# A change to a kernel

A Trainium2 kernel in Tile for eight cores. Each change is traced through the code before it is run; then its result is given, and at the end why.

## The inputs

From the reference program:

~~~python
kernel_name = 'mk_prb_d1_jaxref_r8_286d53'
~~~

The reference program's inputs, by name, type and shape, before any split over the cores:

~~~text
L0_attn_hidden_states: bfloat16 [2, 1024, 256]
L0_attn_Wq: bfloat16 [256, 2048]
L0_attn_Wk: bfloat16 [256, 512]
L0_attn_Wv: bfloat16 [256, 512]
L0_attn_Wo: bfloat16 [2048, 256]
L0_ffn_Wg: bfloat16 [256, 8]
L0_ffn_w1: bfloat16 [8, 256, 1024]
L0_ffn_w2: bfloat16 [8, 1024, 256]
~~~

## The kernel

This version passes the check below.

~~~python
import numpy as np
from concourse import mybir
import concourse.bass as bass
F32 = mybir.dt.float32
BF = mybir.dt.bfloat16
F16 = mybir.dt.float16
I32 = mybir.dt.int32
U32 = mybir.dt.uint32
AF = mybir.ActivationFunctionType
ALU = mybir.AluOpType
AX = mybir.AxisListType
GROUP = [list(range(8))]
EPS = 1e-5
def input_shard_spec():
    e8 = ("core_a", "core_b", "hbm")
    kv = ("core_b", "hbm")
    return {
        "L0_attn_Wq": (None, kv),
        "L0_attn_Wk": (None, kv),
        "L0_attn_Wv": (None, kv),
        "L0_attn_Wo": (kv, None),
        "L0_ffn_w1": (e8, None, None),
        "L0_ffn_w2": (e8, None, None),
    }
def _tables():
    d, n = 128, 1024
    inv = (1.0 / np.float32(10000.0) ** (np.arange(0, d, 2, dtype=np.float32) / np.float32(d))).astype(np.float32)
    f = np.arange(n, dtype=np.float32)[:, None] * inv[None, :]
    c, s = np.cos(f).T, np.sin(f).T
    cos = np.concatenate([c, c], 0).astype(np.float16)
    sin = np.concatenate([-s, s], 0).astype(np.float16)
    return cos, sin
def kernel(tc, ins, outs):
    nc = tc.nc
    x = ins["L0_attn_hidden_states"]
    xf = x.rearrange("b t d -> (b t) d")
    wq_d, wk_d, wv_d, wo_d = (ins["L0_attn_W" + s] for s in "qkvo")
    wg_d, w1_d, w2_d = ins["L0_ffn_Wg"], ins["L0_ffn_w1"], ins["L0_ffn_w2"]
    out = outs[0]
    cos_np, sin_np = _tables()
    cos_d = nc.inline_tensor(cos_np, name="rope_cos")
    sin_d = nc.inline_tensor(sin_np, name="rope_sin")
    pid_s = nc.sync.partition_id()
    pid_v = nc.vector.partition_id()
    nc.scalar.preload_act_table_set("natural_log_exp_and_others")
    with tc.sbuf_pool(name="sb", bufs=1) as sb, tc.sbuf_pool(name="wk", bufs=2) as wkp, \
         tc.psum_pool(name="ps", bufs=2) as ps, tc.tile_pool(name="dr", bufs=1, space=bass.MemoryType.DRAM) as dr:
        FTAG, MB = ("m", 2), 2
        def psS():
            return ps.tile([128, 512], F32, name="S", tag="S", bufs=2)
        def psM(cols=512, dt=F32):
            return ps.tile([128, cols], dt, name="m", tag="m", bufs=MB)
        def psF():
            return ps.tile([128, 512], F32, name=FTAG[0], tag=FTAG[0], bufs=FTAG[1])
        def psG(cols=512, dt=F32):
            return ps.tile([128, cols], dt, name="g", tag="g", bufs=2)
        def psS16(cols, dt):
            return ps.tile([128, cols], dt, name="S", tag="S", bufs=2)
        def psY(cols=258, dt=F32):
            return ps.tile([128, cols], dt, name="y", tag="y", bufs=2)
        xb = sb.tile([128, 8, 256], BF, name="xb")
        xo = sb.tile([128, 2, 256], BF, name="xo")
        xbd = lambda g: xf[bass.ds((pid_s // 4) * 1024 + g * 512, 512), :].rearrange("(n p) d -> p n d", p=128)
        nc.sync.dma_start(out=xb[:, 0:4, :], in_=xbd(0))
        nc.sync.dma_start(out=xo[:], in_=xf[bass.ds(pid_s * 256, 256), :].rearrange("(n p) d -> p n d", p=128))
        nc.sync.dma_start(out=xb[:, 4:8, :], in_=xbd(1))
        wk = sb.tile([128, 2, 128], BF, name="wk")
        nc.scalar.dma_start(out=wk[:], in_=wk_d.rearrange("(k p) e -> p k e", p=128))
        wg = sb.tile([128, 2, 8], BF, name="wg")
        nc.scalar.dma_start(out=wg[:], in_=wg_d.rearrange("(k p) e -> p k e", p=128))
        wq = sb.tile([128, 2, 512], BF, name="wq")
        nc.sync.dma_start(out=wq[:], in_=wq_d.rearrange("(k p) e -> p k e", p=128))
        cos = sb.tile([128, 1024], F16, name="cos")
        sin = sb.tile([128, 1024], F16, name="sin")
        nc.sync.dma_start(out=cos[:], in_=cos_d[:])
        nc.sync.dma_start(out=sin[:], in_=sin_d[:])
        wv = sb.tile([128, 2, 128], BF, name="wv")
        nc.sync.dma_start(out=wv[:], in_=wv_d.rearrange("(k p) e -> p k e", p=128))
        w1 = sb.tile([128, 2, 1024], BF, name="w1")
        w2 = sb.tile([128, 8, 256], BF, name="w2")
        wo = sb.tile([128, 4, 256], BF, name="wo")
        xfin = sb.tile([128, 2, 256], BF, name="xfin")
        xt = x.rearrange("b (c s a) d -> s c a b d", c=8, s=8)
        def late_loads():
            for i in range(2):
                nc.sync.dma_start(out=moe_d[i * 1024:(i + 1) * 1024, :].rearrange("(p n) d -> p (n d)", p=128), in_=zero[:])
            nc.sync.dma_start(out=wo[:], in_=wo_d.rearrange("(k p) f -> p k f", p=128))
            nc.sync.dma_start(out=w1[:], in_=w1_d[0].rearrange("(k p) f -> p k f", p=128))
            nc.sync.dma_start(out=w2[:], in_=w2_d[0].rearrange("(k p) f -> p k f", p=128))
            for c in range(8):
                nc.sync.dma_start(out=xfin[c * 16:(c + 1) * 16], in_=xt[bass.ds(pid_s, 1), c].rearrange("s a b d -> (s a) b d"))
        epst = sb.tile([128, 1], F32, name="epst")
        nc.gpsimd.memset(epst[:], EPS)
        ident = sb.tile([128, 128], BF, name="ident")
        identh = sb.tile([128, 128], F16, name="identh")
        identf = sb.tile([128, 128], F32, name="identf")
        caus = sb.tile([128, 128], BF, name="caus")
        tri = sb.tile([128, 128], BF, name="tri")
        ones = sb.tile([128, 128], BF, name="ones")
        twos = sb.tile([128, 1], BF, name="twos")
        iota_r = sb.tile([128, 128], BF, name="iota_r")
        nc.gpsimd.memset(ones[:], 1.0)
        nc.gpsimd.memset(twos[:], 2.0)
        for t, op in ((ident, ALU.is_equal), (identh, ALU.is_equal), (identf, ALU.is_equal), (caus, ALU.is_ge), (tri, ALU.is_gt)):
            nc.gpsimd.affine_select(t[:], ones[:], pattern=[[1, 128]], compare_op=op, fill=0.0, base=0, channel_multiplier=-1)
        nc.gpsimd.iota(iota_r[:], pattern=[[1, 128]], base=0, channel_multiplier=0, allow_small_or_imprecise_dtypes=True)
        cst = sb.tile([128, 16, 6], BF, name="cst")
        lo_i = sb.tile([128, 3, 16], I32, name="lo_i")
        nc.gpsimd.memset(cst[:], 0.0)
        nc.gpsimd.iota(cst[:, :, 0], pattern=[[128, 16]], base=-4096, channel_multiplier=0, allow_small_or_imprecise_dtypes=True)
        nc.gpsimd.iota(cst[:, :, 1], pattern=[[1, 2], [32, 8]], base=0, channel_multiplier=0, allow_small_or_imprecise_dtypes=True)
        nc.gpsimd.iota(cst[:, :, 2], pattern=[[0, 16]], base=0, channel_multiplier=1, allow_small_or_imprecise_dtypes=True)
        nc.gpsimd.iota(lo_i[:, 0], pattern=[[0, 16]], base=0, channel_multiplier=1)
        nc.vector.tensor_single_scalar(lo_i[:, 1], lo_i[:, 0], 4, ALU.arith_shift_right)
        nc.vector.tensor_single_scalar(lo_i[:, 2], lo_i[:, 0], 15, ALU.bitwise_and)
        nc.vector.tensor_scalar(cst[:, :, 3], lo_i[:, 1], 256.0, -4096.0, ALU.mult, ALU.add)
        nc.vector.tensor_scalar(cst[:, :, 5], lo_i[:, 2], 2.0, None, ALU.mult)
        tieb = sb.tile([128, 8], F32, name="tieb")
        nc.gpsimd.iota(tieb[:], pattern=[[1, 8]], base=0, channel_multiplier=0, allow_small_or_imprecise_dtypes=True)
        iota5 = sb.tile([128, 5], BF, name="iota5")
        nc.gpsimd.iota(iota5[:], pattern=[[1, 5]], base=0, channel_multiplier=0, allow_small_or_imprecise_dtypes=True)
        zero = sb.tile([128, 2048], BF, name="zero")
        nc.gpsimd.memset(zero[:].bitcast(F32), 0.0)
        moe_d = dr.tile([2048, 256], BF, name="moe_d")
        xg = sb.tile([128, 5, 256], BF, name="xg")
        nc.gpsimd.memset(xg[:].bitcast(F32), 0.0)
        z16 = sb.tile([128, 16], F32, name="z16")
        nc.gpsimd.memset(z16[:], 0.0)
        vx = sb.tile([128, 8, 129], BF, name="vx")
        nc.gpsimd.memset(vx[:, :, 128:129], 2.0)
        def after(later, earlier, why):
            tc.add_manual_dep(later.ins, earlier.ins.name, mybir.DependencyInfo(mybir.DependencyClass.NoSync, mybir.DependencyReason.DATA), reason=why)
        def exchange(dst, src, stream, **pat):
            with tc.collective(replica_groups=GROUP, shared_outs=[dst], sems=1, stream=stream) as cc:
                n = cc.remote_dma_broadcast_einops(dst, src, remote_sem=cc.sems[0], **pat)
                return cc.wait_inc(cc.sems[0], n, acquire=[dst])
        def layer_stats(src, n, tag):
            st = sb.tile([128, n, 6], F32, name="st" + tag)
            mv = sb.tile([128, n, 2], F32, name="mv" + tag)
            for i in range(n):
                nc.vector.bn_stats(st[:, i, :], src[:, i, :])
            for i in range(n):
                nc.vector.bn_aggr(mv[:, i, :], st[:, i, :])
            rs = sb.tile([128, n], F32, name="rs" + tag)
            nc.scalar.activation(rs[:], mv[:, :, 1], AF.Ln, bias=epst[:])
            nc.scalar.activation(rs[:], rs[:], AF.Exp, scale=-0.5)
            return mv, rs
        def normalise(dst, src, mv, rs, n, tag, on_act):
            nb = sb.tile([128, n], F32, name="nb" + tag)
            nc.vector.scalar_tensor_tensor(nb[:], mv[:, :, 0], -1.0, rs[:], ALU.mult, ALU.mult)
            for i in range(n):
                if i in on_act:
                    nc.scalar.activation(dst[:, i, :], src[:, i, :], AF.Identity, scale=rs[:, i:i + 1], bias=nb[:, i:i + 1])
                else:
                    nc.vector.tensor_scalar(dst[:, i, :], src[:, i, :], mv[:, i, 0:1], rs[:, i:i + 1], ALU.subtract, ALU.mult)
        def transpose_to(dst, src, t0, ntiles, evac, idt, dt, pst):
            for k in range(2):
                p = pst(1024, dt)
                for i in range(ntiles):
                    nc.tensor.transpose(p[:, i * 128:(i + 1) * 128], src[:, t0 + i, k * 128:(k + 1) * 128], idt[:])
                evac(dst[:, k, t0 * 128:(t0 + ntiles) * 128], p[:, 0:ntiles * 128])
        warm = psY(512)
        for i in range(11):
            nc.tensor.matmul(warm[:], lhsT=ident[:], rhs=ones[:].unsqueeze(1).broadcast_to([128, 4, 128]), start=True, stop=True)
        xn = sb.tile([128, 8, 256], F16, name="xn")
        xnT = sb.tile([128, 2, 1024], F16, name="xnT")
        ek = sb.tile([128, 1024], BF, name="ek")
        l1 = sb.tile([128, 1024], F32, name="l1", tag="l1")
        kb = sb.tile([128, 1024], F16, name="kb")
        ksw = sb.tile([128, 1024], F16, name="ksw")
        kw = sb.tile([128, 1024], F16, name="kw")
        krot = sb.tile([128, 1024], F16, name="krot")
        G = sb.tile([128, 8, 128], F32, name="G", tag="G")
        Gf = G[:].rearrange("p c t -> p (c t)")
        qrot = sb.tile([128, 8, 4, 128], F16, name="qrot")
        eq = sb.tile([128, 8, 4, 128], BF, name="eq")
        qt = sb.tile([128, 8, 4, 128], BF, name="qt")
        rls = sb.tile([128, 8, 4], F32, name="rls")
        rz = sb.tile([128, 40], F32, name="rz")
        rzq = rz[:, 0:32].rearrange("p (c h) -> p c h", c=8)
        rzk = rz[:, 32:40]
        vg = sb.tile([128, 8, 128], BF, name="vg")
        Gm = sb.tile([128, 8], F32, name="Gm")
        D = sb.tile([128, 8, 128], F32, name="D")
        Ep = sb.tile([128, 8, 128], BF, name="Ep")
        En = sb.tile([128, 8, 128], BF, name="En")
        Fd = sb.tile([128, 7], F32, name="Fd")
        Fc = sb.tile([128, 7], F32, name="Fc")
        kt = sb.tile([128, 1024], BF, name="kt")
        ktT = sb.tile([128, 8, 128], BF, name="ktT")
        v3 = lambda a: a.rearrange("p (c t) -> p c t", c=4)
        def proj(p, w, g):
            for k in range(2):
                nc.tensor.matmul(p[:], lhsT=w(k), rhs=xnT[:, k, g * 512:(g + 1) * 512], start=k == 0, stop=k == 1)
        def ln_group(g):
            mvb, rsb = layer_stats(xb[:, g * 4:g * 4 + 4], 4, "b%d" % g)
            normalise(xn[:, g * 4:g * 4 + 4], xb[:, g * 4:g * 4 + 4], mvb, rsb, 4, "b%d" % g, () if g else (1,))
            transpose_to(xnT, xn, g * 4, 4, nc.scalar.copy, identh, F16, psS16)
        def k_group(g):
            ts = slice(g * 512, (g + 1) * 512)
            kp = psY(512)
            proj(kp, lambda k: wk[:, k, :], g)
            nc.vector.tensor_copy(kb[:, ts], kp[:])
            nc.scalar.activation(ek[:, ts], kp[:], AF.Exp)
            nc.sync.dma_start(out=ksw[0:64, ts], in_=kb[64:128, ts])
            nc.sync.dma_start(out=ksw[64:128, ts], in_=kb[0:64, ts])
            nc.scalar.activation(l1[:, ts], ek[:, ts], AF.Ln, bias=1.0)
            nc.vector.tensor_tensor_scan(Gf[:, ts], kp[:], l1[:, ts], 0.0 if g == 0 else Gf[:, 511:512], ALU.add, ALU.subtract)
        def k_rope(g):
            ts = slice(g * 512, (g + 1) * 512)
            (nc.gpsimd if g else nc.vector).tensor_mul(kw[:, ts], kb[:, ts], cos[:, ts])
            nc.vector.tensor_mul(ksw[:, ts], ksw[:, ts], sin[:, ts])
            nc.vector.tensor_add(krot[:, ts], kw[:, ts], ksw[:, ts])
        qbt = {}
        def q_group(g):
            c4 = slice(g * 4, g * 4 + 4)
            ts = slice(g * 512, (g + 1) * 512)
            qbt[g] = qb = sb.tile([128, 4, 512], F16, name="qb%d" % g)
            for hp in range(2):
                qc = wkp.tile([128, 2, 512], F16, name="qc")
                qsw = wkp.tile([128, 2, 512], F16, name="qsw")
                hs = slice(hp * 2, hp * 2 + 2)
                for j in range(2):
                    h = hp * 2 + j
                    qp = psS() if hp else psM()
                    proj(qp, lambda k: wq[:, k, h * 128:(h + 1) * 128], g)
                    nc.scalar.copy(qb[:, h, :], qp[:])
                nc.sync.dma_start(out=qsw[0:64], in_=qb[64:128, hs])
                nc.sync.dma_start(out=qsw[64:128], in_=qb[0:64, hs])
                cs2 = cos[:, ts].unsqueeze(1).broadcast_to([128, 2, 512])
                sn2 = sin[:, ts].unsqueeze(1).broadcast_to([128, 2, 512])
                nc.gpsimd.tensor_mul(qc[:], qb[:, hs], cs2)
                nc.vector.tensor_mul(qsw[:], qsw[:], sn2)
                qo = qrot[:, c4, hs, :].rearrange("p c h t -> p h c t")
                h4 = lambda a: a[:].rearrange("p h (c t) -> p h c t", c=4)
                nc.vector.tensor_add(qo, h4(qc), h4(qsw))
        def v_group(g):
            c4 = slice(g * 4, g * 4 + 4)
            vp = psG()
            for c in range(4):
                for k in range(2):
                    nc.tensor.matmul(vp[:, c * 128:(c + 1) * 128], lhsT=xnT[:, k, (g * 4 + c) * 128:(g * 4 + c + 1) * 128], rhs=wv[:, k, :], start=k == 0, stop=k == 1)
            nc.scalar.copy(vx[:, c4, 0:128], v3(vp[:]))
        def features(g):
            c4 = slice(g * 4, g * 4 + 4)
            ts = slice(g * 512, (g + 1) * 512)
            mp = psG(512)
            for c in range(4):
                nc.tensor.matmul(mp[:, 256 + c:257 + c], lhsT=ek[:, (g * 4 + c) * 128:(g * 4 + c + 1) * 128], rhs=ones[:, 0:1], start=True, stop=True)
            nc.vector.reciprocal(rzk[:, c4], mp[:, 256:260])
            nc.gpsimd.tensor_mul(vg[:, c4], vx[:, c4, 0:128], rzk[:, c4].unsqueeze(2).broadcast_to([128, 4, 128]))
            nc.vector.tensor_copy(Gm[:, c4], G[:, c4, 63])
            nc.gpsimd.tensor_sub(D[:, c4], G[:, c4], Gm[:, c4].unsqueeze(2).broadcast_to([128, 4, 128]))
            nc.scalar.activation(En[:, c4], D[:, c4], AF.Exp, scale=-1.0 / 16)
            nc.vector.tensor_mul(kt[:, ts], ek[:, ts], En[:, c4].rearrange("p c t -> p (c t)"))
            p = mp[:, 0:256].bitcast(BF)
            for c in range(4):
                nc.tensor.transpose(p[:, c * 128:(c + 1) * 128], kt[:, (g * 4 + c) * 128:(g * 4 + c + 1) * 128], ident[:])
            nc.scalar.copy(ktT[:, c4].rearrange("p c d -> p (c d)"), p)
            nc.scalar.activation(Ep[:, c4], D[:, c4], AF.Exp, scale=1.0 / 16)
            for h in range(4):
                nc.scalar.activation(eq[:, c4, h, :], v3(qbt[g][:, h, :]), AF.Exp)
            f = slice(0, 3) if g == 0 else slice(3, 7)
            f1 = slice(f.start + 1, f.stop + 1)
            nc.vector.tensor_sub(Fd[:, f], Gm[:, f1], Gm[:, f])
            nc.scalar.activation(Fc[:, f], Fd[:, f], AF.Exp, scale=1.0 / 16)
            for c in range(4):
                nc.gpsimd.tensor_mul(qt[:, g * 4 + c], eq[:, g * 4 + c], Ep[:, g * 4 + c].unsqueeze(1).broadcast_to([128, 4, 128]))
                for h in range(4):
                    nc.tensor.matmul(mp[:, 260 + c * 4 + h:261 + c * 4 + h], lhsT=eq[:, g * 4 + c, h, :], rhs=twos[:], start=True, stop=True)
            nc.vector.reciprocal(rzq[:, c4].rearrange("p c h -> p (c h)"), mp[:, 260:276])
        lgs = {}
        oh_t = [None]
        def logits():
            mvo, rso = layer_stats(xo, 2, "o")
            xoT = sb.tile([128, 2, 256], BF, name="xoT")
            p = psG(512, BF)
            for k in range(2):
                for n in range(2):
                    nc.tensor.transpose(p[:, k * 256 + n * 128:k * 256 + n * 128 + 128], xo[:, n, k * 128:(k + 1) * 128], ident[:])
            nc.vector.tensor_copy(xoT[:].rearrange("p k t -> p (k t)"), p[:])
            lg = psG(256)
            for n in range(2):
                for k in range(2):
                    nc.tensor.matmul(lg[:, n * 8:n * 8 + 8], lhsT=xoT[:, k, n * 128:(n + 1) * 128], rhs=wg[:, k, 0:8], start=k == 0, stop=k == 1)
            for k in range(2):
                nc.tensor.matmul(lg[:, 16:24], lhsT=ones[:], rhs=wg[:, k, 0:8], start=k == 0, stop=k == 1)
            lgm = sb.tile([128, 2, 8], F32, name="lgm")
            cs = sb.tile([128, 8], F32, name="cs")
            nc.vector.tensor_copy(cs[:], lg[:, 16:24])
            tmp8 = sb.tile([128, 2, 8], F32, name="tmp8")
            for n in range(2):
                nc.vector.scalar_tensor_tensor(tmp8[:, n, :], cs[:], mvo[:, n, 0:1], lg[:, n * 8:n * 8 + 8], ALU.mult, ALU.subtract)
                nc.vector.tensor_scalar(tmp8[:, n, :], tmp8[:, n, :], rso[:, n:n + 1], -1.0, ALU.mult, ALU.mult)
                nc.vector.scalar_tensor_tensor(lgm[:, n, :], tieb[:], -2.0 ** -22, tmp8[:, n, :], ALU.mult, ALU.add)
            lgT = sb.tile([16, 128], F32, name="lgT")
            pt = lg[:, 128:256]
            nc.tensor.transpose(pt[0:16, :], lgm[:].rearrange("p n e -> p (n e)"), identf[:])
            nc.vector.tensor_copy(lgT[:], pt[0:16, :])
            lgs[0] = LGT = sb.tile([16, 8, 128], F32, name="LGT")
            exchange(LGT[:], lgT[:], "lg", repeat="R p t -> S p R t")
        idx = sb.tile([128, 10], U32, name="idx")
        def route():
            LGT = lgs[0]
            rp = psM(256)
            for r in range(8):
                nc.tensor.transpose(rp[:, r * 16:r * 16 + 16], LGT[:, r, :], identf[0:16, 0:16])
            LG = sb.tile([128, 16, 8], F32, name="LG")
            nc.vector.tensor_copy(LG[:].rearrange("p t e -> p (t e)"), rp[:, 0:128])
            m1 = sb.tile([128, 16], F32, name="m1")
            nc.vector.reduce_max(m1[:], LG[:], axis=AX.X)
            eqm = sb.tile([128, 16, 8], F32, name="eqm")
            nc.vector.tensor_tensor(eqm[:], LG[:], m1[:].unsqueeze(2).broadcast_to([128, 16, 8]), ALU.is_equal)
            L2 = sb.tile([128, 16, 8], F32, name="L2")
            nc.vector.scalar_tensor_tensor(L2[:], eqm[:], -1e30, LG[:], ALU.mult, ALU.add)
            m2 = sb.tile([128, 16], F32, name="m2")
            nc.vector.reduce_max(m2[:], L2[:], axis=AX.X)
            sel = sb.tile([128, 16], BF, name="sel")
            nc.vector.tensor_tensor(sel[:], LG[:, :, bass.ds(pid_v, 1)].rearrange("p t e -> p (t e)"), m2[:], ALU.is_ge)
            nc.tensor.matmul(rp[:, 128:144], lhsT=tri[:], rhs=sel[:], start=True, stop=True)
            nc.tensor.matmul(rp[:, 144:160], lhsT=ones[:], rhs=sel[:], start=True, stop=True)
            tot = sb.tile([128, 16], F32, name="tot")
            nc.vector.tensor_copy(tot[:], rp[:, 144:160])
            inc = sb.tile([128, 16], F32, name="inc")
            nc.vector.tensor_tensor_scan(inc[:], tot[:], z16[:], 4096.0, ALU.add, ALU.add)
            pos = sb.tile([128, 16], F32, name="pos")
            nc.vector.tensor_sub(pos[:], inc[:], tot[:])
            nc.vector.tensor_add(pos[:], pos[:], rp[:, 128:144])
            posi = sb.tile([128, 16], I32, name="posi")
            nc.vector.scalar_tensor_tensor(posi[:], sel[:], -4096.0, pos[:], ALU.mult, ALU.add)
            rgi = sb.tile([128, 2, 16], I32, name="rgi")
            nc.vector.tensor_single_scalar(rgi[:, 0], posi[:], 127, ALU.bitwise_and)
            nc.vector.tensor_single_scalar(rgi[:, 1], posi[:], 7, ALU.arith_shift_right)
            rg = sb.tile([128, 2, 16], F32, name="rg")
            nc.vector.tensor_copy(rg[:], rgi[:])
            gm = sb.tile([128, 16, 5], BF, name="gm")
            nc.vector.tensor_tensor(gm[:], iota5[:].unsqueeze(1).broadcast_to([128, 16, 5]),
                                    rg[:, 1].unsqueeze(2).broadcast_to([128, 16, 5]), ALU.is_equal)
            oh_t[0] = oh = sb.tile([128, 16, 128], BF, name="oh")
            for n in range(16):
                nc.vector.tensor_scalar(oh[:, n, :], iota_r[:], rg[:, 0, n:n + 1], None, ALU.is_equal)
            Rr = sb.tile([128, 16, 6, 5], BF, name="Rr")
            nc.vector.tensor_tensor(Rr[:], gm[:].unsqueeze(2).broadcast_to([128, 16, 6, 5]),
                                    cst[:].unsqueeze(3).broadcast_to([128, 16, 6, 5]), ALU.mult)
            ip = rp[:, 160:170]
            for n in range(16):
                for k in range(3):
                    nc.tensor.matmul(ip, lhsT=oh[:, n, :], rhs=Rr[:, n, 2 * k:2 * k + 2, :].rearrange("p a b -> p (a b)"), start=n == 0 and k == 0, stop=n == 15 and k == 2)
            nc.vector.tensor_scalar_add(idx[:], ip, 4096.0)
            for s in range(5):
                nc.gpsimd.indirect_dma_start(out=xg[:, s, :], out_offset=None, in_=xf, in_offset=bass.IndirectOffsetOnAxis(ap=idx[:, s:s + 1], axis=0), oob_is_err=False)
        part = sb.tile([128, 8, 256], BF, name="part")
        Sp = sb.tile([128, 8, 128], BF, name="Sp")
        gnt, ynt = {}, {}
        Tc = [None]
        def states(g):
            U = psG()
            n = 4 if g == 0 else 3
            for c in range(n):
                nc.tensor.matmul(U[:, c * 128:(c + 1) * 128], lhsT=ktT[:, g * 4 + c, :], rhs=vg[:, g * 4 + c, :], start=True, stop=True)
            for c in range(g * 4, g * 4 + n):
                u = U[:, (c % 4) * 128:(c % 4 + 1) * 128]
                T = wkp.tile([128, 128], F32, name="T")
                if c == 0:
                    nc.vector.tensor_copy(T[:], u)
                else:
                    nc.vector.scalar_tensor_tensor(T[:], Tc[0][:], Fc[:, c - 1:c], u, ALU.mult, ALU.add)
                if c == 4:
                    nc.scalar.activation(Sp[:, c], Tc[0][:], AF.Copy, scale=Fc[:, c - 1:c])
                if c != 3:
                    nc.scalar.activation(Sp[:, c + 1], T[:], AF.Copy, scale=Fc[:, c:c + 1])
                Tc[0] = T
        def gla(c):
            qc = qt[:, c].rearrange("p h t -> p (h t)")
            a = psG()
            nc.tensor.matmul(a[:], lhsT=kt[:, c * 128:(c + 1) * 128], rhs=qc, start=True, stop=True)
            Am = wkp.tile([128, 4, 128], BF, name="Am")
            nc.vector.scalar_tensor_tensor(Am[:], a[:].rearrange("p (h t) -> p h t", h=4), rzk[:, c:c + 1], caus[:].unsqueeze(1).broadcast_to([128, 4, 128]), ALU.mult, ALU.mult)
            go = psG()
            for h in range(4):
                nc.tensor.matmul(go[:, h * 128:(h + 1) * 128], lhsT=Am[:, h, :], rhs=vx[:, c, 0:128], start=True, stop=c == 0)
                if c > 0:
                    nc.tensor.matmul(go[:, h * 128:(h + 1) * 128], lhsT=qt[:, c, h, :], rhs=Sp[:, c], start=False, stop=True)
            gnt[c] = gn = wkp.tile([128, 4, 128], BF, name="gn", bufs=4)
            nc.vector.tensor_mul(gn[:], go[:].rearrange("p (h d) -> p h d", h=4), rzq[:, c].unsqueeze(2).broadcast_to([128, 4, 128]))
        def soft(c):
            PT = wkp.tile([128, 8, 512], BF, name="PT")
            qr = qrot[:, c].rearrange("p h t -> p (h t)")
            for i in [c] + list(range(c)):
                s = psS()
                nc.tensor.matmul(s[:], lhsT=krot[:, i * 128:(i + 1) * 128], rhs=qr, start=True, stop=True)
                nc.scalar.activation(PT[:, i, :], s[:], AF.Exp, scale=128 ** -0.5)
                if i == c:
                    nc.gpsimd.affine_select(PT[:, c, :], PT[:, c, :], pattern=[[0, 4], [1, 128]], compare_op=ALU.is_ge, fill=0.0, base=0, channel_multiplier=-1)
            ynt[c] = yn = wkp.tile([128, 4, 128], BF, name="yn", bufs=3)
            for hp in range(2):
                y = psY()
                for j in range(2):
                    h = hp * 2 + j
                    order = [0, c] + list(range(1, c)) if c else [0]
                    for n, i in enumerate(order):
                        nc.tensor.matmul(y[:, j * 129:j * 129 + 129], lhsT=PT[:, i, h * 128:(h + 1) * 128], rhs=vx[:, i, :], start=n == 0, stop=n == c)
                y2 = y[:].rearrange("p (b d) -> p b d", b=2)
                rl = rls[:, c, hp * 2:hp * 2 + 2]
                nc.vector.reciprocal(rl, y2[:, :, 128])
                nc.vector.tensor_mul(yn[:, hp * 2:hp * 2 + 2], y2[:, :, 0:128], rl.unsqueeze(2).broadcast_to([128, 2, 128]))
        def fin(c):
            of = psF()
            o, w = of[:, 0:256].bitcast(BF), of[:, 256:512]
            f4 = lambda t: t[:].rearrange("p h d -> p (h d)")
            on = ynt[c]
            (nc.vector if c > 5 else nc.gpsimd).tensor_add(f4(on), f4(on), f4(gnt[c]))
            for h in range(4):
                nc.tensor.transpose(o[:, h * 128:(h + 1) * 128], on[:, h, :], ident[:])
            oT = wkp.tile([128, 4, 128], BF, name="oT")
            nc.scalar.copy(oT[:].rearrange("p h t -> p (h t)"), o)
            for h in range(4):
                nc.tensor.matmul(w, lhsT=oT[:, h, :], rhs=wo[:, h, :], start=h == 0, stop=h == 3)
            nc.scalar.copy(part[:, c, :], w)
        hT = sb.tile([128, 8, 640], BF, name="hT")
        def moe_in():
            mvg, rsg = layer_stats(xg, 5, "g")
            xgn = sb.tile([128, 5, 256], F16, name="xgn")
            normalise(xgn, xg, mvg, rsg, 5, "g", (1, 4))
            xgT = sb.tile([128, 2, 640], F16, name="xgT")
            transpose_to(xgT, xgn, 0, 5, nc.scalar.copy, identh, F16, psM)
            gl = psM(40)
            for s in range(5):
                for k in range(2):
                    nc.tensor.matmul(gl[:, s * 8:s * 8 + 8], lhsT=xgT[:, k, s * 128:(s + 1) * 128], rhs=wg[:, k, 0:8], start=k == 0, stop=k == 1)
            gl3 = gl[:, 0:40].rearrange("p (s e) -> p s e", s=5)
            gx = sb.tile([128, 5], F32, name="gx")
            nc.vector.reduce_max(gx[:], gl3, axis=AX.X)
            ge = sb.tile([128, 5, 8], F32, name="ge")
            nc.vector.tensor_sub(ge[:], gl3, gx[:].unsqueeze(2).broadcast_to([128, 5, 8]))
            nc.scalar.activation(ge[:], ge[:], AF.Exp)
            gs = sb.tile([128, 5], F32, name="gs")
            nc.vector.reduce_sum(gs[:], ge[:], axis=AX.X)
            nc.vector.reciprocal(gs[:], gs[:])
            gate = sb.tile([128, 5], F32, name="gate")
            nc.vector.tensor_mul(gate[:], gs[:], ge[:, :, bass.ds(pid_v, 1)].rearrange("p s e -> p (s e)"))
            return xgT, gate
        def moe_up(xgT, f0):
            for f in range(f0, f0 + 4):
                s = psM(512)
                for k in range(2):
                    nc.tensor.matmul(s[:], lhsT=w1[:, k, f * 128:(f + 1) * 128], rhs=xgT[:, k, 0:512], start=k == 0, stop=k == 1)
                if f % 2:
                    nc.vector.tensor_scalar_max(hT[:, f, 0:512], s[:], 0.0)
                else:
                    nc.scalar.activation(hT[:, f, 0:512], s[:], AF.Relu)
            s = psM(512)
            for f in range(4):
                for k in range(2):
                    nc.tensor.matmul(s[:, f * 128:(f + 1) * 128], lhsT=w1[:, k, (f0 + f) * 128:(f0 + f + 1) * 128], rhs=xgT[:, k, 512:640], start=k == 0, stop=k == 1)
            nc.vector.tensor_scalar_max(hT[:, f0:f0 + 4, 512:640], s[:].rearrange("p (f t) -> p f t", f=4), 0.0)
        eo = sb.tile([128, 5, 256], BF, name="eo")
        scat = []
        def moe_down(gate, s0, n):
            e = psM(512)
            for s in range(s0, s0 + n):
                o = e[:, (s - s0) * 256:(s - s0 + 1) * 256]
                for f in range(8):
                    nc.tensor.matmul(o, lhsT=hT[:, f, s * 128:(s + 1) * 128], rhs=w2[:, f, :], start=f == 0, stop=f == 7)
                nc.scalar.activation(eo[:, s, :], o, AF.Copy, scale=gate[:, s:s + 1])
                d = nc.gpsimd.indirect_dma_start(out=moe_d[:, :], out_offset=bass.IndirectOffsetOnAxis(ap=idx[:, 5 + s:6 + s], axis=0), in_=eo[:, s, :], in_offset=None, oob_is_err=False)
                for b in scat:
                    tc.declare_no_dep(d.ins, b.ins, reason="distinct rows")
                scat.append(d)
        mo = sb.tile([128, 8, 512], BF, name="mo")
        pin = sb.tile([128, 8, 256], BF, name="pin", tag="G")
        t4 = sb.tile([128, 4, 512], BF, name="t4", tag="l1")
        acc = sb.tile([128, 512], BF, name="acc")
        f2 = sb.tile([128, 2, 2, 256], BF, name="f2")
        res = sb.tile([128, 512], BF, name="res")
        res2 = sb.tile([32, 514], BF, name="res2")
        pin2 = sb.tile([128, 2, 256], BF, name="pin2")
        selb = sb.tile([128, 2, 48], BF, name="selb")
        nc.gpsimd.memset(selb[:], 0.0)
        for b in range(2):
            with nc.allow_low_precision("zeros and ones"):
                nc.vector.reduce_sum(selb[:, b, 16:32], ident[:, b * 64:b * 64 + 64].rearrange("p (j a) -> p a j", j=4), axis=AX.X)
        fint = sb.tile([128, 8, 514], BF, name="fint")
        def send(c0, n):
            if (c0, n) == (6, 2):
                return exchange(pin2[:], part[:, c0:c0 + n, :], "part%d" % c0, rearrange="R (S a) c f -> S (R a) c f")
            r = slice(c0 * 16, (c0 + n) * 16)
            exchange(pin[r], part[:, c0:c0 + n, :], "part%d" % c0, rearrange="R (S a) c f -> S (c a) R f")
        def moe_sum():
            nc.vector.tensor_add(t4[:], mo[:, 0:4], mo[:, 4:8])
            nc.vector.tensor_add(t4[:, 0:2], t4[:, 0:2], t4[:, 2:4])
            nc.vector.tensor_add(t4[:, 0], t4[:, 0], t4[:, 1])
            nc.vector.tensor_add(acc[:], t4[:, 0], xfin[:].rearrange("p b d -> p (b d)"))
        def finish(c0, n):
            r = slice(c0 * 16, (c0 + n) * 16)
            last = (c0, n) == (6, 2)
            rs = res2[:] if last else res[r]
            if last:
                p = psM(512)
                for b in range(2):
                    o = p[0:16 * n, b * 256:(b + 1) * 256]
                    nc.tensor.matmul(o, lhsT=ident[:, c0 * 16:(c0 + n) * 16], rhs=acc[:, b * 256:(b + 1) * 256], start=True, stop=False)
                    for c in range(n):
                        nc.tensor.matmul(o, lhsT=selb[:, b, 16 - 16 * c:48 - 16 * c], rhs=pin2[:, c, :], start=False, stop=c == n - 1)
                    (nc.vector.tensor_copy if b else nc.scalar.copy)(rs[:, b * 256:(b + 1) * 256], o)
            else:
                p4 = pin[r].rearrange("p (b j) f -> p b j f", b=2)
                nc.vector.tensor_add(f2[r], p4[:, :, 0:2], p4[:, :, 2:4])
                nc.vector.tensor_add(f2[r, :, 0], f2[r, :, 0], f2[r, :, 1])
                nc.vector.tensor_add(rs.rearrange("p (b f) -> p b f", b=2), acc[r].rearrange("p (b f) -> p b f", b=2), f2[r, :, 0])
            w = 514 if last else 512
            fv = fint[:, c0:c0 + n, 0:w]
            exchange(fv, rs[:, 0:w], "res%d" % c0, repeat="R (c a) f -> S (R a) c f", sizes=dict(c=n))
            for b in range(2):
                o5 = out[b].rearrange("(c p) d -> p c d", p=128)
                (nc.sync if b == 0 else nc.scalar).dma_start(out=o5[:, c0:c0 + n, :], in_=fv[:, :, b * 256:(b + 1) * 256])
        bad = sb.tile([128, 1], BF, name="bad")
        def checks():
            ok = sb.tile([128, 88], F32, name="ok")
            d2 = D[:, :, 0:128:127].rearrange("p c t -> p t c")
            ok2 = ok[:, 72:88].rearrange("p (t c) -> p t c", t=2)
            for o, v, lo, hi in ((ok[:, 0:32], rls[:].rearrange("p c h -> p (c h)"), 1e-34, 1e32), (ok[:, 32:72], rz[:], 1e-10, 1e10), (ok2, d2, -288.0, 288.0)):
                nc.vector.tensor_single_scalar(o, v, lo, ALU.is_ge)
                nc.vector.scalar_tensor_tensor(o, v, hi, o, ALU.is_le, ALU.mult)
            okm = sb.tile([128, 1], F32, name="okm")
            nc.vector.tensor_reduce(okm[:], ok[:], axis=AX.X, op=ALU.min)
            nc.vector.tensor_scalar(bad[:], okm[:], -1.0, 1.0, ALU.mult, ALU.add)
            p = psM(256)
            nc.tensor.matmul(p[:, 0:1], lhsT=ones[:], rhs=bad[:], start=True, stop=True)
            nc.vector.tensor_scalar_min(res2[:, 512:514], p[0:32, 0:1].broadcast_to([32, 2]), 1.0)
        def exact():
            flat = lambda t: t[:].rearrange("p a b -> p (a b)")
            flat4 = lambda t: t[:].rearrange("p a b c -> p (a b c)")
            decay = flat(t4).bitcast(F32)
            kF = flat(D)
            qF = flat(qbt[0]).bitcast(F32)
            tmp = flat(qbt[1]).bitcast(F32)
            ks, qs, vT = kt, eq, ek
            win = flat(oh_t[0])[:, 0:256]
            bt = flat(Ep)[:, 0:512]
            S = flat(xn).bitcast(F32)[:, 0:512]
            Sc = flat(w1).bitcast(F32)[:, 0:128]
            prod = flat(w2).rearrange("p (h t) -> p h t", h=4)
            oT = flat4(qt).rearrange("p (h t) -> p h t", h=4)
            sc = flat(hT).bitcast(F32)[:, 0:1024]
            P = flat(hT)[:, 2048:3072]
            PTx = flat(hT)[:, 3072:4096]
            sm = sb.tile([128, 8], F32, name="sm")
            halves = (slice(0, 512), slice(512, 1024))
            def rope(dst, w):
                for g, ts in enumerate(halves):
                    p, r = psM(512), psM(512)
                    for k in range(2):
                        nc.tensor.matmul(p[:], lhsT=w(k), rhs=xnT[:, k, ts], start=k == 0, stop=k == 1)
                    for u in range(2):
                        for k in range(2):
                            nc.tensor.matmul(r[u * 64:u * 64 + 64, :], lhsT=w(k)[:, 64 - u * 64:128 - u * 64], rhs=xnT[:, k, ts], start=k == 0, stop=k == 1)
                    nc.vector.tensor_mul(tmp[:, ts], r[:], sin[:, ts])
                    nc.vector.tensor_mul(dst[:, ts], p[:], cos[:, ts])
                    nc.vector.tensor_add(dst[:, ts], dst[:, ts], tmp[:, ts])
                    if dst is kF:
                        nc.vector.tensor_scalar(tmp[:, ts], p[:], -1.0, None, ALU.mult)
                        nc.vector.tensor_tensor(tmp[:, ts], tmp[:, ts], p[:], ALU.min)
                        nc.scalar.activation(tmp[:, ts], tmp[:, ts], AF.Exp)
                        nc.scalar.activation(tmp[:, ts], tmp[:, ts], AF.Ln, bias=1.0)
                        nc.vector.scalar_tensor_tensor(tmp[:, ts], p[:], 0.0, tmp[:, ts], ALU.min, ALU.subtract)
                        nc.scalar.activation(decay[:, ts], tmp[:, ts], AF.Exp, scale=1.0 / 16)
            def feature(dst, w, c):
                p = psM(256)
                for k in range(2):
                    nc.tensor.matmul(p[:, 0:128], lhsT=xnT[:, k, c * 128:(c + 1) * 128], rhs=w(k), start=k == 0, stop=k == 1)
                nc.vector.reduce_max(sm[:, 0:1], p[:, 0:128], axis=AX.X)
                nc.vector.tensor_scalar(sm[:, 1:2], sm[:, 0:1], -1.0, None, ALU.mult)
                nc.scalar.activation(tmp[:, 0:128], p[:, 0:128], AF.Exp, bias=sm[:, 1:2])
                nc.vector.reduce_sum(sm[:, 2:3], tmp[:, 0:128], axis=AX.X)
                nc.vector.reciprocal(sm[:, 2:3], sm[:, 2:3])
                nc.vector.tensor_scalar(P[:, 0:128], tmp[:, 0:128], sm[:, 2:3], None, ALU.mult)
                t = p[:, 128:192].bitcast(BF)
                nc.tensor.transpose(t, P[:, 0:128], ident[:])
                nc.vector.tensor_copy(dst, t)
            nc.gpsimd.memset(win, 0.0)
            nc.gpsimd.memset(win[:, 127:128], 1.0)
            nc.gpsimd.memset(Sc, 0.0)
            wkh = lambda k: wk[:, k, :]
            rope(kF, wkh)
            for c in range(8):
                feature(ks[:, c * 128:(c + 1) * 128], wkh, c)
                for h in range(4):
                    feature(qs[:, c, h, :], lambda k: wq[:, k, h * 128:(h + 1) * 128], c)
            for g, ts in enumerate(halves):
                p = psM(512)
                for k in range(2):
                    nc.tensor.matmul(p[:], lhsT=wv[:, k, :], rhs=xnT[:, k, ts], start=k == 0, stop=k == 1)
                nc.vector.tensor_copy(vT[:, ts], p[:])
            for g, ts in enumerate(halves):
                acc4 = [psS(), psS(), psY(512), psY(512)]
                for a in acc4:
                    nc.tensor.matmul(a[:], lhsT=win[:, 128:256], rhs=vT[:, ts], start=True, stop=False)
                with tc.For_i(0, 128, 1) as dv:
                    vb = psM(512)
                    nc.tensor.matmul(vb[:], lhsT=ident[:, bass.ds(dv, 1)].broadcast_to([128, 128]), rhs=vT[:, ts], start=True, stop=True)
                    nc.vector.tensor_mul(bt, ks[:, ts], vb[:])
                    nc.vector.tensor_tensor_scan(S, decay[:, ts], bt, Sc[:, bass.ds(dv, 1)], ALU.mult, ALU.add)
                    nc.vector.tensor_copy(Sc[:, bass.ds(dv, 1)], S[:, 511:512])
                    for h in range(4):
                        nc.vector.tensor_mul(prod[:, h, :].rearrange("p (c t) -> p c t", c=4), qs[:, g * 4:g * 4 + 4, h, :], S.rearrange("p (c t) -> p c t", c=4))
                        nc.tensor.matmul(acc4[h][:], lhsT=win[:, bass.ds(127 - dv, 128)], rhs=prod[:, h, :], start=False, stop=False)
                for a in acc4:
                    nc.tensor.matmul(a[:], lhsT=win[:, 128:256], rhs=vT[:, ts], start=False, stop=True)
                for h in range(4):
                    nc.vector.tensor_scalar(oT[:, h, ts], acc4[h][:], 0.5, None, ALU.mult)
            for h in range(4):
                rope(qF, lambda k: wq[:, k, h * 128:(h + 1) * 128])
                for c in range(8):
                    for ts in halves:
                        p = psM(512)
                        nc.tensor.matmul(p[:], lhsT=qF[:, c * 128:(c + 1) * 128], rhs=kF[:, ts], start=True, stop=True)
                        nc.scalar.activation(sc[:, ts], p[:], AF.Copy, scale=128 ** -0.5)
                    nc.gpsimd.affine_select(sc, sc, pattern=[[-1, 1024]], compare_op=ALU.is_ge, fill=-3e38, base=c * 128, channel_multiplier=1)
                    nc.vector.reduce_max(sm[:, 0:1], sc, axis=AX.X)
                    nc.vector.tensor_scalar(sm[:, 1:2], sm[:, 0:1], -1.0, None, ALU.mult)
                    nc.scalar.activation(sc, sc, AF.Exp, bias=sm[:, 1:2])
                    nc.vector.reduce_sum(sm[:, 2:3], sc, axis=AX.X)
                    nc.vector.reciprocal(sm[:, 2:3], sm[:, 2:3])
                    nc.vector.tensor_scalar(P, sc, sm[:, 2:3], 0.5, ALU.mult, ALU.mult)
                    p = psS16(1024, BF)
                    for i in range(8):
                        nc.tensor.transpose(p[:, i * 128:(i + 1) * 128], P[:, i * 128:(i + 1) * 128], ident[:])
                    nc.vector.tensor_copy(PTx, p[:])
                    y = psY()
                    for i in range(8):
                        nc.tensor.matmul(y[:, 0:128], lhsT=vx[:, i, 0:128], rhs=PTx[:, i * 128:(i + 1) * 128], start=i == 0, stop=i == 7)
                    oc = oT[:, h, c * 128:(c + 1) * 128]
                    nc.vector.tensor_add(oc, oc, y[:, 0:128])
            for c in range(8):
                w = psM(256)
                for h in range(4):
                    nc.tensor.matmul(w[:], lhsT=oT[:, h, c * 128:(c + 1) * 128], rhs=wo[:, h, :], start=h == 0, stop=h == 3)
                nc.scalar.copy(part[:, c, :], w[:])
        def guard():
            p = psM(256)
            nc.tensor.matmul(p[0:1, 0:1], lhsT=ones[:, 0:1], rhs=fint[:, 7, 512:513], start=True, stop=True)
            flag = sb.tile([1, 1], I32, name="flag")
            nc.vector.tensor_copy(flag[:], p[0:1, 0:1])
            f = nc.values_load(flag[0:1, 0:1], min_val=0, max_val=128)
            with tc.If(f > 0):
                exact()
                send(0, 8)
                finish(0, 8)
        ln_group(0)
        k_group(0)
        q_group(0)
        logits()
        ln_group(1)
        k_group(1)
        k_rope(0)
        q_group(1)
        with tc.high_priority():
            route()
        v_group(0)
        soft(0)
        k_rope(1)
        late_loads()
        features(0)
        soft(1)
        states(0)
        gla(0)
        soft(2)
        gla(1)
        fin(0)
        v_group(1)
        gla(2)
        fin(1)
        soft(3)
        gla(3)
        fin(2)
        features(1)
        with tc.high_priority():
            xgT, gate = moe_in()
        soft(4)
        states(1)
        fin(3)
        for f in (0, 4):
            moe_up(xgT, f)
        send(0, 4)
        gla(4)
        for s, n in ((0, 2), (2, 2), (4, 1)):
            moe_down(gate, s, n)
        exchange(mo[:], moe_d[:, :].rearrange("(s p b) d -> s p (b d)", s=8, b=2), "moe", rearrange="R S p f -> S p R f")
        soft(5)
        gla(5)
        fin(4)
        gla(6)
        soft(6)
        fin(5)
        send(4, 2)
        moe_sum()
        finish(0, 4)
        gla(7)
        soft(7)
        fin(6)
        fin(7)
        send(6, 2)
        finish(4, 2)
        checks()
        finish(6, 2)
        guard()
~~~

## The check

Each version is built for the chip and then run in the instruction-level simulator with its race detector on. The run must end, and the outputs must be finite and agree with the reference within bounds. A version can fail by a data race, a semaphore race, a deadlock, NaN or inf, wrong values, a read of memory that it has not written, or a refusal by the build. The simulator fills memory that was never written with NaN and refuses most reads of bytes that still belong to an earlier tile. Tile gives a tile its slot at its first write; tiles of one tag take their slots in the order in which the code first writes them, while other ready work may be reordered; a deadlock over slots is found when the kernel is built.

## Change 1, to the kernel above

~~~diff
--- before.py
+++ after.py
@@ -45,7 +45,7 @@
     nc.scalar.preload_act_table_set("natural_log_exp_and_others")
     with tc.sbuf_pool(name="sb", bufs=1) as sb, tc.sbuf_pool(name="wk", bufs=2) as wkp, \
          tc.psum_pool(name="ps", bufs=2) as ps, tc.tile_pool(name="dr", bufs=1, space=bass.MemoryType.DRAM) as dr:
-        FTAG, MB = ("m", 2), 2
+        FTAG, MB = ("f", 1), 1
         def psS():
             return ps.tile([128, 512], F32, name="S", tag="S", bufs=2)
         def psM(cols=512, dt=F32):
~~~

### Trace

1. The diff has one hunk. `FTAG, MB = ("m", 2), 2` becomes `("f", 1), 1`. `psM` now asks for tag "m" with `bufs=1`. `psF` now asks for a separate tag "f" with `bufs=1`. No shapes, semaphores or indices change.

2. PSUM space. Every tile in these tags is at most 2 KiB per partition: 512 F32, or 1024 two-byte elements. The old sum is S 2 + m 2 + g 2 + y 2 = 8 banks. The new sum is S 2 + m 1 + f 1 + g 2 + y 2 = 8 banks. The Trainium skill gives 8 banks of 2 KiB per partition, so the pool fits exactly.

3. Tag "f" use. Only `fin(c)` calls `psF`, and it holds one tile `of`, with `o` in columns 0:256 and `w` in 256:512. For c=0 the transposes write `o`, `nc.scalar.copy(oT..., o)` reads it, the four matmuls write `w`, and `nc.scalar.copy(part[:, c, :], w)` reads it last. The tile for c=1 then takes the slot, and likewise up to c=7. No accessor of `of` needs a later "f" tile, so one buffer only costs overlap.

4. Tag "m" in the main line. Does any main-line holder need a second "m" tile? In `q_group`, hp=0 makes two `qp` tiles, each written by `proj` and emptied by `nc.scalar.copy(qb[:, h, :], qp[:])` before the next is needed. In `route`, `rp` stays live from the LGT transposes to `nc.vector.tensor_scalar_add(idx[:], ip, 4096.0)`, and everything between uses SBUF and `rp` itself. LGT comes from `logits`, which uses `psG`, so `rp`, once it holds the slot, never waits on another "m" tile.

5. Later main-line holders. `moe_in` makes two transpose tiles through `transpose_to(..., psM)`, each emptied by its `evac`; `gl` follows, last read by the `tensor_sub` into `ge`. `moe_up` has one `s` at a time, each drained to `hT`. `moe_down` has one `e` per call, drained by the activations into `eo`. `checks`, `finish(6, 2)` and `guard` hold one `p` each, in that order, and `checks` does not depend on the `p` of `finish`. The main line is serial over "m" and has no cycle.

6. `exact()` sits under `with tc.If(f > 0)`. The branch is taken only at run time, but its instructions and tiles are traced and scheduled at build whatever `flag` turns out to be. Its "m" uses therefore count.

7. `rope` opens with `p, r = psM(512), psM(512)`. Are both live at once? For the first call, `rope(kF, wkh)`, g=0: two matmuls write `p`, which takes the only "m" slot at that first write. Next, `nc.tensor.matmul(r[u * 64:u * 64 + 64, :], ...)` is the first write of `r` and needs a slot, so it must wait for the release of `p`.

8. When can `p` be released? Its readers are `tensor_mul(dst[:, ts], p[:], cos[:, ts])` and, since `dst is kF`, `tensor_scalar(tmp[:, ts], p[:], -1.0, ...)`, the `tensor_tensor` with min, and `scalar_tensor_tensor(tmp[:, ts], p[:], 0.0, ...)`. The first needs nothing from `r`. Could reordering then free `p`?

9. The `tensor_scalar` into `tmp[:, ts]` overwrites bytes that `tensor_add(dst[:, ts], dst[:, ts], tmp[:, ts])` reads. That add in turn needs `tensor_mul(tmp[:, ts], r[:], sin[:, ts])`. These are tracked write-after-read and read-after-write dependencies, so no reordering moves the `tensor_scalar` ahead. The chain is: release of `p` needs the later `p` reads, which need the add, which needs the read of `r`, which needs the write of `r`, which needs the release of `p`. It closes on itself on the first trip. With two buffers `r` had its own slot, so the cycle is new.

10. The rest of `exact`. `feature` holds one `p`, with `t` as a view inside it. The loop has one `vb` per trip beside S and y accumulators, whose counts are unchanged. The calls `rope(qF, ...)` skip the kF branch, so there `p` could be read out independently of `r`; they add no certain cycle. The score tiles are one at a time.

11. Ranking. The space sum fits and the main line closes, so nothing is met ahead of the slot cycle in `rope(kF, wkh)`. That cycle holds on every schedule, because data dependencies and a single slot make it. A deadlock over slots is found while the kernel is built, even though the branch may never run. The forecast is a deadlock at build.

Verdict before the run: it deadlocks (chance of passing: 3 in 100).

### Result

The version deadlocked.

~~~text
concourse.bass_interp.DeadlockException: Deadlock detected!
Tile m_1505 (needed by I-1508, InstMatmult from kernel.py::557) is waiting for a slot of tag 'm' (without tag= or offset=, a tile's tag is its name) of pool 'ps' (bufs=1); all of that tag's slots are held by m_1504.
If the tiles on a line above must be live at the same time, raise bufs= for their tag or give some of them another tag.
Core 0, ins I-1509, InstMatmult from kernel.py::557 deadlocked waiting for instruction I-1508, InstMatmult from kernel.py::557 to start in instruction I-1509
Core 0, ins I-1510, InstMatmult from kernel.py::557 deadlocked waiting for instruction I-1509, InstMatmult from kernel.py::557 to start in instruction I-1510
Core 0, ins I-1512, InstTensorTensor from kernel.py::558 deadlocked waiting for instruction I-1509, InstMatmult from kernel.py::557 to complete in instruction I-1512
Core 0, ins I-1512, InstTensorTensor from kernel.py::558 deadlocked waiting for instruction I-1511, InstMatmult from kernel.py::557 to complete in instruction I-1512
Core 0, ins I-1514, InstTensorTensor from kernel.py::560 deadlocked waiting for instruction I-1512, InstTensorTensor from kernel.py::558 to complete in instruction I-1514
Core 0, ins I-1515, InstTensorScalarPtr from kernel.py::562 deadlocked waiting for instruction I-1512, InstTensorTensor from kernel.py::558 to complete in instruction I-1515
Core 0, ins I-1515, InstTensorScalarPtr from kernel.py::562 deadlocked waiting for instruction I-1514, InstTensorTensor from kernel.py::560 to complete in instruction I-1515
Core 0, ins I-1516, InstTensorTensor from kernel.py::563 deadlocked
~~~

## Trying a fix

Steps 7 to 9 found it: m_1504 is `p` of `rope`, m_1505 is `r`, whose first write I-1508 waits; I-1515, a reader of `p`, waits for I-1512 and I-1514. `r` needs its own slot; tag "f", idle there, supplies it within eight banks.

~~~diff
--- before.py
+++ after.py
@@ -550,5 +550,5 @@
             def rope(dst, w):
                 for g, ts in enumerate(halves):
-                    p, r = psM(512), psM(512)
+                    p, r = psM(512), psF()
                     for k in range(2):
                         nc.tensor.matmul(p[:], lhsT=w(k), rhs=xnT[:, k, ts], start=k == 0, stop=k == 1)
~~~

With `r` in tag "f", its matmuls no longer wait for `p`, so the add and then every later reader of `p` can run, and both slots free before the second half. The tile of `psF` has the same 128 by 512 F32 shape, and the total stays 8 banks. The last `fin` tile drains through `part` without the branch. No other printed place needs two live "m" tiles; a hidden second fault is the small remaining risk. Chance of passing: 93 in 100.

The patched version passed the check.

The pass confirms that `r` in tag "f" closes the fault, that the "m" and "f" users get by with one slot each, and that 8 banks suffice; the patched version was not run on a chip. The patch cures the fault, keeps the whole change and adds no wait to the main line; in `rope` each tile must drain before the tile of its tag in the second half is written. `psS()` for `r` is another place by the code.

## Why change 1 failed

The rule is that two tiles of one tag that must be live together need two slots, and a tile keeps its slot until its last accessor is done. It comes from Tile giving a slot at the first write. Before the change `MB` was 2, so `r` had a slot beside `p` in `rope`, whatever the order of the reads through `tmp`.

On a chip. The build stops while the instructions are being ordered, so no program exists and nothing reaches a chip.

The trace in hindsight. The forecast was right, and steps 7 to 9 decided it. The bank sums in step 2 recount to 8 before and after, and the patched version fits the same 8. Step 3 holds by the code, and the pass of the patched version agrees with it. The deadlock settles step 6: the body under `tc.If(f > 0)` is scheduled at build. Both runs bear out steps 4 and 5 as far as slots go: the main line gets by with one "m" slot. For `feature`, the loop and the score tiles, step 10 also holds for slots, since the patched version builds with `rope` as the one place mended. What it says of `rope(qF, ...)` rests on the code alone, because the patch moves `r` to tag "f" in those calls too.

To carry over. When a change lowers the buffer count of a tile tag, look at every user of that tag, including code inside a rarely taken branch, for two tiles live at once where a later use of the first depends on the second.
